# Attention and MoE layer pipeline: deeper softmax lookahead, double-buffered expert rows, and slot ranking and row scatter re-staged across VectorE and GpSimd

A Trainium2 kernel in raw Bass, reviewed for correctness before it was run.

## The reference

~~~python
import numpy as np
import jax
import jax.numpy as jnp
def _softmax(x, axis=-1):
    return jax.nn.softmax(x, axis=axis)
def _gelu(x):
    return jax.nn.gelu(x, approximate=True)
def _silu(x):
    return jax.nn.silu(x)
def _sigmoid(x):
    return jax.nn.sigmoid(x)
def _layernorm(x, axis=-1, eps=1e-05):
    m = jnp.mean(x, axis=axis, keepdims=True)
    v = jnp.var(x, axis=axis, keepdims=True)
    return (x - m) / jnp.sqrt(v + eps)
def _scatter_add(tgt, idx, src, axis=0):
    return tgt.at[idx].add(src)
def _segment_sum(src, seg, n):
    return jax.ops.segment_sum(src, seg, n)
kernel_name = 'mk_seq_preln_d1_jaxref_r8_4e3b61'
def setup_inputs(seed: int=0):
    np.random.seed(seed)
    _w = jnp.asarray
    def _L0_attn_setup():
        import jax, jax.numpy as jnp
        import numpy as np
        T, N, D, H = (128, 32, 128, 128)
        LR = 0.001
        def _recon(params, z):
            W1, b1, W2, b2 = params
            h = jax.nn.gelu(z @ W1.T + b1, approximate=False)
            return z + h @ W2.T + b2
        key = jax.random.key(seed)
        ks = jax.random.split(key, 6)
        sd = 1.0 / np.sqrt(D)
        sh = 1.0 / np.sqrt(H)
        s4 = 1.0 / np.sqrt(H // 4)
        return {'in_seq': jax.random.normal(ks[0], (T, N, D), jnp.float32), 't_k': jax.random.normal(ks[1], (H, D), jnp.float32) * sd, 't_v': jax.random.normal(ks[2], (H, D), jnp.float32) * sd, 't_q': jax.random.normal(ks[3], (H, D), jnp.float32) * sd, 'W1': jax.random.normal(ks[4], (H // 4, H), jnp.float32) * sh, 'b1': jnp.zeros((H // 4,), jnp.float32), 'W2': jax.random.normal(ks[5], (H, H // 4), jnp.float32) * s4, 'b2': jnp.zeros((H,), jnp.float32)}
    _L0_attn_in = _L0_attn_setup()
    def _L0_ffn_setup():
        import math
        import jax
        import jax.numpy as jnp
        import numpy as np
        B, T, D = (1, 256, 128)
        H, KV, DH = (16, 4, 64)
        E, TOPK, DFF = (32, 4, 128)
        WINDOW = 128
        EPS = 1e-05
        ROPE_BASE = 150000.0
        ROPE_SCALE = 32.0
        def _rmsnorm(x, w):
            rms = jax.lax.rsqrt(jnp.mean(x * x, axis=-1, keepdims=True) + EPS)
            return w * (x * rms)
        def _apply_rope(x, sin, cos):
            x1, x2 = (x[..., ::2], x[..., 1::2])
            out = jnp.stack([x1 * cos - x2 * sin, x1 * sin + x2 * cos], axis=-1)
            return out.reshape(x.shape)
        key = jax.random.key(seed)
        ks = jax.random.split(key, 12)
        s = 0.02
        return {'x': jax.random.normal(ks[0], (B, T, D), jnp.float32), 'attn_norm_w': 1.0 + 0.02 * jax.random.normal(ks[1], (D,), jnp.float32), 'ffn_norm_w': 1.0 + 0.02 * jax.random.normal(ks[2], (D,), jnp.float32), 'qkv_w': s * jax.random.normal(ks[3], (D, H * DH + 2 * KV * DH), jnp.float32), 'qkv_b': s * jax.random.normal(ks[4], (H * DH + 2 * KV * DH,), jnp.float32), 'proj_w': s * jax.random.normal(ks[5], (H * DH, D), jnp.float32), 'proj_b': s * jax.random.normal(ks[6], (D,), jnp.float32), 'attn_sink': 0.5 * jax.random.normal(ks[7], (H,), jnp.float32), 'gate_w': s * jax.random.normal(ks[8], (D, E), jnp.float32), 'gate_b': s * jax.random.normal(ks[9], (E,), jnp.float32), 'W_up': s * jax.random.normal(ks[10], (E, D, 2 * DFF), jnp.float32), 'W_down': s * jax.random.normal(ks[11], (E, DFF, D), jnp.float32)}
    _L0_ffn_in = _L0_ffn_setup()
    _d = {'L0_attn_in_seq': _L0_attn_in['in_seq'], 'L0_attn_t_k': _L0_attn_in['t_k'], 'L0_attn_t_v': _L0_attn_in['t_v'], 'L0_attn_t_q': _L0_attn_in['t_q'], 'L0_attn_W1': _L0_attn_in['W1'], 'L0_attn_b1': _L0_attn_in['b1'], 'L0_attn_W2': _L0_attn_in['W2'], 'L0_attn_b2': _L0_attn_in['b2'], 'L0_ffn_attn_norm_w': _L0_ffn_in['attn_norm_w'], 'L0_ffn_ffn_norm_w': _L0_ffn_in['ffn_norm_w'], 'L0_ffn_qkv_w': _L0_ffn_in['qkv_w'], 'L0_ffn_qkv_b': _L0_ffn_in['qkv_b'], 'L0_ffn_proj_w': _L0_ffn_in['proj_w'], 'L0_ffn_proj_b': _L0_ffn_in['proj_b'], 'L0_ffn_attn_sink': _L0_ffn_in['attn_sink'], 'L0_ffn_gate_w': _L0_ffn_in['gate_w'], 'L0_ffn_gate_b': _L0_ffn_in['gate_b'], 'L0_ffn_W_up': _L0_ffn_in['W_up'], 'L0_ffn_W_down': _L0_ffn_in['W_down']}
    _x0 = _d['L0_attn_in_seq']
    _d['L0_attn_in_seq'] = jax.random.normal(jax.random.fold_in(jax.random.key(seed), 1), (16, 256, 128), dtype=_x0.dtype)
    del _x0
    return _d
def reference(L0_attn_in_seq, L0_attn_t_k, L0_attn_t_v, L0_attn_t_q, L0_attn_W1, L0_attn_b1, L0_attn_W2, L0_attn_b2, L0_ffn_attn_norm_w, L0_ffn_ffn_norm_w, L0_ffn_qkv_w, L0_ffn_qkv_b, L0_ffn_proj_w, L0_ffn_proj_b, L0_ffn_attn_sink, L0_ffn_gate_w, L0_ffn_gate_b, L0_ffn_W_up, L0_ffn_W_down):
    def _L0_attn_ref(in_seq, t_k, t_v, t_q, W1, b1, W2, b2):
        import jax, jax.numpy as jnp
        import numpy as np
        T, N, D, H = (128, 32, 128, 128)
        LR = 0.001
        def _recon(params, z):
            W1, b1, W2, b2 = params
            h = jax.nn.gelu(z @ W1.T + b1, approximate=False)
            return z + h @ W2.T + b2
        def loss_fn(params, z, y):
            return jnp.mean((_recon(params, z) - y) ** 2)
        def step(params, x):
            z = x @ t_k.T
            y = x @ t_v.T
            grads = jax.grad(loss_fn)(params, z, y)
            new_params = jax.tree_util.tree_map(lambda p, g: jax.lax.stop_gradient(p - LR * g), params, grads)
            out = _recon(new_params, x @ t_q.T)
            return (new_params, out)
        _, outs = jax.lax.scan(step, (W1, b1, W2, b2), in_seq)
        return outs
    def _L0_ffn_ref(x, attn_norm_w, ffn_norm_w, qkv_w, qkv_b, proj_w, proj_b, attn_sink, gate_w, gate_b, W_up, W_down):
        import math
        import jax
        import jax.numpy as jnp
        import numpy as np
        B, T, D = (1, 256, 128)
        H, KV, DH = (16, 4, 64)
        E, TOPK, DFF = (32, 4, 128)
        WINDOW = 128
        EPS = 1e-05
        ROPE_BASE = 150000.0
        ROPE_SCALE = 32.0
        def _rmsnorm(x, w):
            rms = jax.lax.rsqrt(jnp.mean(x * x, axis=-1, keepdims=True) + EPS)
            return w * (x * rms)
        def _apply_rope(x, sin, cos):
            x1, x2 = (x[..., ::2], x[..., 1::2])
            out = jnp.stack([x1 * cos - x2 * sin, x1 * sin + x2 * cos], axis=-1)
            return out.reshape(x.shape)
        Bx, Tx, Dx = x.shape
        h = _rmsnorm(x, attn_norm_w)
        qkv = h @ qkv_w + qkv_b
        q = qkv[..., :H * DH].reshape(Bx, Tx, H, DH).transpose(0, 2, 1, 3)
        k = qkv[..., H * DH:H * DH + KV * DH].reshape(Bx, Tx, KV, DH).transpose(0, 2, 1, 3)
        v = qkv[..., H * DH + KV * DH:].reshape(Bx, Tx, KV, DH).transpose(0, 2, 1, 3)
        pos = jnp.arange(Tx, dtype=jnp.float32) / ROPE_SCALE
        inv_freq = 1.0 / ROPE_BASE ** (jnp.arange(0, DH, 2, dtype=jnp.float32) / DH)
        freqs = pos[:, None] * inv_freq[None, :]
        sin, cos = (jnp.sin(freqs), jnp.cos(freqs))
        q = _apply_rope(q, sin, cos)
        k = _apply_rope(k, sin, cos)
        rep = H // KV
        k = jnp.repeat(k, rep, axis=1)
        v = jnp.repeat(v, rep, axis=1)
        logits = jnp.einsum('bhqd,bhkd->bhqk', q, k) / math.sqrt(DH)
        i = jnp.arange(Tx)[:, None]
        j = jnp.arange(Tx)[None, :]
        mask = (j > i) | (i - j > WINDOW)
        logits = jnp.where(mask, -jnp.inf, logits)
        lse = jax.nn.logsumexp(logits, axis=-1, keepdims=True)
        denom_log = jnp.logaddexp(lse, attn_sink.reshape(1, H, 1, 1))
        attn = jnp.exp(logits - denom_log)
        y = jnp.einsum('bhqk,bhkd->bhqd', attn, v)
        y = y.transpose(0, 2, 1, 3).reshape(Bx, Tx, H * DH)
        x = x + (y @ proj_w + proj_b)
        h2 = _rmsnorm(x, ffn_norm_w).reshape(Bx * Tx, Dx)
        glogits = h2 @ gate_w + gate_b
        topv, topi = jax.lax.top_k(glogits, TOPK)
        gw = jax.nn.softmax(topv, axis=-1)
        N = Bx * Tx
        combine = jnp.zeros((N, E), x.dtype).at[jnp.arange(N)[:, None], topi].add(gw)
        def body(acc, we):
            wu, wd, ce = we
            ug = h2 @ wu
            u, g = (ug[:, :DFF], ug[:, DFF:])
            return (acc + ce[:, None] * (jax.nn.silu(g) * u @ wd), None)
        y2, _ = jax.lax.scan(body, jnp.zeros_like(h2), (W_up, W_down, combine.T))
        return x + y2.reshape(Bx, Tx, Dx)
    x = L0_attn_in_seq
    x = x + _L0_attn_ref(_layernorm(x, axis=-1), L0_attn_t_k, L0_attn_t_v, L0_attn_t_q, L0_attn_W1, L0_attn_b1, L0_attn_W2, L0_attn_b2)
    x = x + _L0_ffn_ref(_layernorm(x, axis=-1), L0_ffn_attn_norm_w, L0_ffn_ffn_norm_w, L0_ffn_qkv_w, L0_ffn_qkv_b, L0_ffn_proj_w, L0_ffn_proj_b, L0_ffn_attn_sink, L0_ffn_gate_w, L0_ffn_gate_b, L0_ffn_W_up, L0_ffn_W_down)
    return x
_drawn_inputs = setup_inputs
def setup_inputs(seed=0):
    import zlib
    import numpy as np
    out = dict(_drawn_inputs(seed))
    spreads = {'L0_attn_b1': (0.0, 0.1), 'L0_attn_b2': (0.0, 0.1)}
    factors = {'L0_attn_t_k': 8.0,
     'L0_attn_t_v': 8.0,
     'L0_ffn_attn_norm_w': 8.0,
     'L0_ffn_ffn_norm_w': 8.0,
     'L0_ffn_qkv_w': 4.43,
     'L0_ffn_qkv_b': 8.0,
     'L0_ffn_proj_w': 4.651,
     'L0_ffn_proj_b': 6.765,
     'L0_ffn_attn_sink': 8.0,
     'L0_ffn_gate_w': 8.0,
     'L0_ffn_gate_b': 8.0,
     'L0_ffn_W_up': 8.0,
     'L0_ffn_W_down': 8.0}
    for name, (base, spread) in spreads.items():
        noise = np.random.default_rng([zlib.crc32(name.encode()), seed]).standard_normal(out[name].shape)
        drawn = base * np.exp(spread * noise) if base else spread * noise
        out[name] = jnp.asarray(drawn.astype(out[name].dtype))
    for name, factor in factors.items():
        out[name] = (out[name] * factor).astype(out[name].dtype)
    return out
~~~

## The kernel before

This version passed the check below.

Parts that the change does not touch are left out, as marked.

~~~python
from contextlib import ExitStack
import concourse.bass as bass
import concourse.mybir as mybir
F32 = mybir.dt.float32
BF16 = mybir.dt.bfloat16
I32 = mybir.dt.int32
U32 = mybir.dt.uint32
ALU = mybir.AluOpType
ACT = mybir.ActivationFunctionType
AX = mybir.AxisListType
P = 128
SEQS, TOK, D = 16, 256, 128
TPS = TOK // P
TILES = SEQS * TPS
HID = 32
LR = 0.001
GRAD_SCALE = -LR * 2.0 / (TOK * D)
HEADS, KV, DH = 16, 4, 64
PAIRS = HEADS // 2
HALF = DH // 2
QKV = (HEADS + 2 * KV) * DH
UNITS = 12
CHUNKS = 3 * TPS
EXPERTS, TOPK, DFF = 32, 4, 128
EPS = 1e-5
TINY = 1e-30
INV_SQRT_2PI = 0.3989422804014327
REGION = SEQS * TOK + P
MAX_TILES = 160
GROUP = 4
GROUPS = MAX_TILES // GROUP
TAIL = MAX_TILES - SEQS * TOK * TOPK // P
ROWS = EXPERTS * REGION + TAIL * P
def tiles(ap):
    return ap.rearrange("p (t d) -> p t d", t=TPS)
def hold(eng, sem, value, held):
    eng.wait_ge(sem, value)
    eng.sem_inc(held, 1)
def after(eng, sem, value):
    if not isinstance(value, int) or value > 0:
        eng.wait_ge(sem, value)
# ... lines 42 to 50 left out
def program(nc, a, out):
    with ExitStack() as ctx:
        def sb(name, shape, dt=F32):
            return ctx.enter_context(nc.sbuf_tensor(name, shape, dt))
# ... lines 55 to 82 left out
        m["xs"] = nc.dram_tensor("expert_rows", [ROWS, D], F32, kind="Internal").ap()
        m["ys"] = nc.dram_tensor("expert_out", [MAX_TILES * P, D], F32, kind="Internal").ap()
        for n in ("attn_loaded", "moe_loaded", "tail_zeroed"):
            m[n] = ctx.enter_context(nc.semaphore(n))
# ... lines 87 to 91 left out
ATTN_LOADS, MOE_LOADS = 4, 2
def prepare(m):
    nc, a = m["nc"], m["a"]
    with ExitStack() as ctx:
        def sb(name, shape, dt=F32):
            return ctx.enter_context(nc.sbuf_tensor(name, shape, dt))
        def sem(name):
            return ctx.enter_context(nc.semaphore(name))
        NB = QKV + D + EXPERTS
# ... lines 101 to 131 left out
        def _(sp):
# ... lines 133 to 139 left out
            for j in range(TAIL):
                row = EXPERTS * REGION + j * P
                sp.dma_start(m["xs"][row:row + P, :], m["zeros"][:]).then_inc(m["tail_zeroed"], 16)
            sp.wait_ge(loaded, 16 * (len(small) + 1))
        @block.gpsimd
        def _(pool):
            nc.gpsimd.memset(m["zeros"][:], 0.0).then_inc(filled, 1)
            nc.gpsimd.memset(m["neghalf"][:], -0.5)
# ... lines 148 to 173 left out
def layers(m):
    nc, x, ident = m["nc"], m["x"], m["ident"]
    fast, fast2, b1 = m["fast"], m["fast2"], m["b1"]
    with ExitStack() as ctx:
        def sb(name, shape, dt=F32):
            return ctx.enter_context(nc.sbuf_tensor("l_" + name, shape, dt))
        def ps(name):
            return ctx.enter_context(nc.psum_tensor("l_" + name, [P, 512], F32))
# ... lines 182 to 187 left out
        a_tok, expo, tanh, num, den, inv, cdf, apdf, da = (
            sb(n, [P, TPS, HID]) for n in "a_tok expo tanh num den inv cdf apdf da".split())
        warm = sb("warm", [1, 1])
        stats, mv = sb("stats", [P, TPS, 6]), sb("mv", [P, TPS, 2])
        mean_all, rs_all = sb("mean_all", [P, TILES]), sb("rs_all", [P, TILES])
        rs, sq, rms = sb("rs", [P, TPS]), sb("sq", [P, TPS]), sb("rms", [P, TPS])
        hn, hT = sb("hn", [P, TPS, D]), sb("hT", [P, TOK])
        t_cos, t_sin = sb("t_cos", [P, 512]), sb("t_sin", [P, 512])
        qT = sb("qT", [P, 2, PAIRS, TOK])
        kpad = sb("kpad", [P, 2, 2, 2, TOK])
        vv = sb("vv", [P, 2, TPS, KV * DH])
        mx, nm, es, sums, rec = (sb(n, [P, 2, 4]) for n in "mx nm es sums rec".split())
        prob, probT = sb("prob", [P, 2, 512]), sb("probT", [P, 2, 512])
        yT = sb("yT", [P, 2, PAIRS, TOK])
        xx, x2, x2sq, h2 = (sb(n, [P, TPS, D]) for n in "xx x2 x2sq h2".split())
        ss, h2T = sb("ss", [P, TPS]), sb("h2T", [P, TOK])
        glog, top, idx = sb("glog", [P, TPS, EXPERTS]), sb("top", [P, TPS, 8]), sb("idx", [P, TPS, 8], U32)
        idxf, ntop, wsum = sb("idxf", [P, TPS, 8]), sb("ntop", [P, TPS]), sb("wsum", [P, TPS])
        wexp, wrec = sb("wexp", [P, TPS, TOPK]), sb("wrec", [P, TPS])
        hot, prod = sb("hot", [P, TPS, TOPK, EXPERTS]), sb("prod", [P, TPS, TOPK, EXPERTS])
        picked, place = sb("picked", [P, TPS, EXPERTS], BF16), sb("place", [P, TPS, EXPERTS])
        slotf, slot = sb("slotf", [P, TPS, TOPK]), sb("slot", [P, TPS * TOPK], U32)
        score = [ps(f"score{i}") for i in range(3)]
        turned = [ps(f"turned{i}") for i in range(2)]
        side_q, side_f, side_g = ps("side_q"), ps("side_f"), ps("side_g")
        names = (
            "ready stat0 rs0 xn xT_ps xT z_ps zT a_ps aT az_ps a_tok z expo gelu tanh slope apdf sloped "
            "rT_ps rT hr_ps h r dh_ps da g_ps w out_ps x1 "
            "stat small norms hn hn_ps hT qkv_ps cos sin added qk_ps qk_out v_out "
            "s_ps mx nm es_in exped den rec normed t_ps probT y_ps yT "
            "proj_ps xx x2 ss rms2 h2 h2_ps h2T gate_ps glog top w_in wexp wrec idx idxf hot picked rank_ps "
            "place prod slotf slot sent x_sum held_v held_p").split()
        s = {n: ctx.enter_context(nc.semaphore("l_" + n)) for n in names}
        block = ctx.enter_context(nc.Block())
        FIRST, LAST = 4, SEQS - 3
        def live(k):
            return not isinstance(k, int) or 0 <= k < SEQS
        def run(eng, iteration):
            for n in range(FIRST):
                iteration(n, n % 2)
            with eng.Fori(0, (LAST + 1 - FIRST) // 2) as j:
                for par in range(2):
                    iteration(j * 2 + (FIRST + par), par)
            for n in range(LAST + 1, SEQS + 4):
                iteration(n, n % 2)
        def tile_of(q, t):
            return bass.ds(q * TPS + t, 1)
        def at_unit(n, par, u):
            A, p = n - 3, (par + 1) % 2
            if u >= UNITS:
                A, p, u = A + 1, 1 - p, u - UNITS
            elif u < 0:
                A, p, u = A - 1, 1 - p, u + UNITS
            return A, p, u, A * UNITS + (u + 1)
        @block.tensor
        def _(pe):
            mm, tr = nc.tensor.matmul, nc.tensor.transpose
            def bias(dst, c0, c1):
                mm(dst, m["ones_bf"][0:3, :], m["bias3"][:, c0:c1], start=True, stop=False)
            def scores(n, par, u):
                A, ap, u, done = at_unit(n, par, u)
                if not live(A):
                    return
# ... lines 251 to 255 left out
                if u == 6:
                    pe.wait_ge(s["qk_out"], A * CHUNKS + CHUNKS)
                after(pe, s["exped"], done - 3)
                if second:
                    mm(dst[:], m["ident_bf"][:], m["mask2"][:], start=True, stop=False)
# ... lines 261 to 294 left out
            def x_turn(n, par):
                F = n
# ... lines 297 to 303 left out
            def z_products(n, par):
                F, O = n, n - 1
# ... lines 306 to 315 left out
            def a_products(n, par):
                F, O = n, n - 1
# ... lines 318 to 326 left out
            def z_rows(n, par):
                F = n
# ... lines 329 to 337 left out
            def residual_cols(n, par):
                F = n
# ... lines 340 to 346 left out
            def residual_rows(n, par):
                F = n
# ... lines 349 to 359 left out
            def hidden_grad(n, par):
                F = n
# ... lines 362 to 369 left out
            def output(n, par):
                O = n - 1
                if not live(O):
                    return
                after(pe, s["da"], n + 1 if live(n) else 0)
                if not live(n):
                    pe.wait_ge(s["gelu"], n + 1)
                for t in range(TPS):
                    dst, tok = side_f[:, t * P:(t + 1) * P], slice(t * P, (t + 1) * P)
                    mm(dst, xnT[:, 1 - par, tok], m["tqT"][:], start=True, stop=False)
                    ins = mm(dst, hT2[:, 1, tok], fast2[:], start=False, stop=True)
                ins.then_inc(s["out_ps"], 1)
            def gradients(n, par):
                F, B = n, n - 4
                if not live(F):
                    return
                pe.wait_ge(s["da"], F + 1)
                after(pe, s["place"], 3 * (B + 1))
                for t in range(TPS):
                    mm(side_g[:, HID:2 * HID], r[:, t, :], h[:, t, 0:HID], start=(t == 0), stop=(t == TPS - 1))
                for t in range(TPS):
                    mm(side_g[0:HID + 1, P:2 * P], h[:, t, :], r[:, t, :], start=(t == 0), stop=(t == TPS - 1))
                for t in range(TPS):
                    mm(side_g[:, 0:HID], z[:, t, :], da[:, t, :], start=(t == 0), stop=(t == TPS - 1))
                for t in range(TPS):
                    ins = mm(side_g[0:HID, 2 * P:2 * P + 1], da[:, t, :], h[:, t, HID:HID + 1],
                             start=(t == 0), stop=(t == TPS - 1))
                ins.then_inc(s["g_ps"], 1)
            def norm_turn(n, par):
                O = n - 1
# ... lines 400 to 403 left out
                for t in range(TPS):
                    ins = tr(side_f[:, t * P:(t + 1) * P], hn[:, t, :], ident[:])
                ins.then_inc(s["hn_ps"], 1)
            def qkv(n, par, c):
                N = n - 2
# ... lines 409 to 411 left out
                if c == 0:
                    pe.wait_ge(s["hT"], N + 1)
                after(pe, s["qk_out"], N * CHUNKS + c)
                bias(side_q[:], part * 512, (part + 1) * 512)
                mm(side_q[:], hT[:, t * P:(t + 1) * P], m["wqkv"][:, part * 512:(part + 1) * 512],
                   start=False, stop=True).then_inc(s["qkv_ps"], 1)
            def qk_turn(n, par, c):
                N = n - 2
# ... lines 420 to 427 left out
            def project(n, par, t):
                B = n - 4
                cols = slice(t * P, (t + 1) * P)
                bias(side_g[:, cols], QKV, QKV + D)
                for p in range(PAIRS):
                    ins = mm(side_g[:, cols], yT[:, par, p, cols], m["wproj"][:, p, :], start=False,
                             stop=(p == PAIRS - 1))
                ins.then_inc(s["proj_ps"], 1)
            def project_second(n, par):
                B = n - 4
                if not live(B):
                    return
                after(pe, s["w"], 3 * (n if live(n - 1) else 0))
                pe.wait_ge(s["yT"], B * UNITS + UNITS - 1)
                project(n, par, 1)
            def project_first(n, par):
                B = n - 4
                if not live(B):
                    return
                pe.wait_ge(s["yT"], B * UNITS + UNITS)
                project(n, par, 0)
            def h2_turn(n, par):
                B = n - 4
                if not live(B):
                    return
                pe.wait_ge(s["h2"], B * TPS + TPS)
                for t in range(TPS):
                    ins = tr(side_g[:, t * P:(t + 1) * P], h2[:, t, :], ident[:])
                ins.then_inc(s["h2_ps"], 1)
            def gate(n, par):
                B = n - 4
                if not live(B):
                    return
                pe.wait_ge(s["h2T"], B + 1)
                for t in range(TPS):
                    cols = slice(t * EXPERTS, (t + 1) * EXPERTS)
                    bias(side_g[:, cols], QKV + D, QKV + D + EXPERTS)
                    ins = mm(side_g[:, cols], h2T[:, t * P:(t + 1) * P], m["gate"][:], start=False, stop=True)
                ins.then_inc(s["gate_ps"], 1)
            def ranks(n, par):
                B = n - 4
                if not live(B):
                    return
                pe.wait_ge(s["picked"], B * TPS + TPS)
                for t in range(TPS):
                    cols = slice(t * EXPERTS, (t + 1) * EXPERTS)
                    mm(side_g[:, cols], m["ones_bf"][:], m["masksum"][:], start=True, stop=False)
                    if t == 1:
                        mm(side_g[:, cols], m["ones_bf"][:], picked[:, 0, :], start=False, stop=False)
                    ins = mm(side_g[:, cols], m["before"][:], picked[:, t, :], start=False, stop=True)
                ins.then_inc(s["rank_ps"], 1)
            side = {0: [x_turn], 1: [z_products, project_second], 2: [a_products, project_first], 3: [z_rows],
                    5: [residual_cols, h2_turn], 6: [residual_rows, gate], 7: [hidden_grad], 8: [output],
                    9: [ranks], 11: [norm_turn, gradients]}
            def iteration(n, par):
                for u in range(UNITS):
# ... lines 484 to 487 left out
                    if u % 2 == 1:
                        qk_turn(n, par, u // 2)
                    for stage in side.get(u, []):
                        stage(n, par)
                    turn_probs(n, par, u)
            pe.wait_ge(s["ready"], 4)
            pe.wait_ge(m["attn_loaded"], ATTN_LOADS * 16)
            run(pe, iteration)
        @block.vector
        def _(v):
            V = nc.vector
            def softmax(n, par, u):
                A, ap, u0, done = at_unit(n, par, u)
                A1, ap1, u1, done1 = at_unit(n, par, u + 1)
                if live(A):
                    cols = unit(u0)[2]
                    b, w = u0 % 2, cols.stop - cols.start
                    v.wait_ge(s["exped"], done)
                    V.tensor_tensor(sums[:, b, 0:w], sums[:, b, 0:w], es[:, b, 0:w], ALU.add).then_inc(s["den"], 1)
                if live(A1):
                    cols1 = unit(u1)[2]
                    b1_, w1 = u1 % 2, cols1.stop - cols1.start
                    sink = m["negsink"][:, cols1]
                    v.wait_ge(s["s_ps"], done1)
                    V.tensor_reduce(mx[:, b1_, 0:w1], score[u1 % 3][:].rearrange("p (h k) -> p h k", h=w1), AX.X,
                                    ALU.max).then_inc(s["mx"], 1)
                if live(A):
                    v.wait_ge(s["den"], done)
                    V.reciprocal(rec[:, b, 0:w], sums[:, b, 0:w]).then_inc(s["rec"], 1)
                if live(A1):
                    v.wait_ge(s["mx"], done1)
                    V.scalar_tensor_tensor(out=nm[:, b1_, 0:w1], in0=mx[:, b1_, 0:w1], scalar=-0.125, in1=sink,
                                           op0=ALU.mult, op1=ALU.min).then_inc(s["nm"], 1)
                if live(A):
# ... lines 522 to 526 left out
                    ins.then_inc(s["normed"], 1)
                if live(A1):
                    v.wait_ge(s["nm"], done1)
                    V.tensor_tensor(es[:, b1_, 0:w1], nm[:, b1_, 0:w1], sink, ALU.subtract).then_inc(s["es_in"], 1)
            def x_norm(n, par):
                F = n + 1
# ... lines 533 to 538 left out
            def a_bias(n, par):
                F, O = n, n - 1
# ... lines 541 to 546 left out
            def a_rows(n, par):
                F = n
# ... lines 549 to 557 left out
            def slope_pdf(n, par):
                F = n
# ... lines 560 to 571 left out
            def slope_cdf(n, par):
                F = n
# ... lines 574 to 583 left out
            def hidden_grad(n, par):
                F = n
# ... lines 586 to 590 left out
            def output(n, par):
                O = n - 1
# ... lines 593 to 603 left out
            def normed_rows(n, par):
                O = n - 1
                if not live(O):
                    return
                v.wait_ge(s["norms"], O + 1)
                for t in range(TPS):
                    V.tensor_scalar(hn[:, t, :], x[:, tile_of(O, t), :].squeeze(1), mv[:, t, 0:1], rms[:, t:t + 1],
                                    ALU.subtract, ALU.mult).then_inc(s["hn"], 1)
            def update(n, par):
                F = n - 1
# ... lines 614 to 622 left out
            def rope(n, par, c):
                N = n - 2
# ... lines 625 to 629 left out
                src = side_q[:, 0:heads * DH].rearrange("p (h a f) -> p h a f", h=heads, a=2)
                cos = m["rope"][:, t, 0, :][:, None, None, :].broadcast_to([P, heads, 2, HALF])
                sin = m["rope"][:, t, 1, :][:, None, :].broadcast_to([P, heads, HALF])
                dc = t_cos[:, 0:heads * DH].rearrange("p (h a f) -> p h a f", h=heads, a=2)
                dn = t_sin[:, 0:heads * DH].rearrange("p (h a f) -> p h a f", h=heads, a=2)
# ... lines 635 to 638 left out
            def attended(n, par):
                B = n - 4
                if not live(B):
                    return
                after(v, s["x_sum"], B)
                for t in range(TPS):
                    V.tensor_scalar(xx[:, t, :], x[:, tile_of(B, t), :].squeeze(1), mean_all[:, tile_of(B, t)],
                                    rs_all[:, tile_of(B, t)], ALU.subtract, ALU.mult).then_inc(s["xx"], 1)
                v.wait_ge(s["xx"], TPS * B + TPS)
                v.wait_ge(s["proj_ps"], TPS * B + TPS)
                V.tensor_tensor(x2[:], tiles(side_g[:, 0:TOK]), xx[:], ALU.add).then_inc(s["x2"], 1)
                v.wait_ge(s["x2"], B + 1)
                for t in range(TPS):
                    V.tensor_tensor_reduce(out=x2sq[:, t, :], in0=x2[:, t, :], in1=x2[:, t, :], scale=1.0,
                                           scalar=0.0, op0=ALU.mult, op1=ALU.add,
                                           accum_out=ss[:, t:t + 1]).then_inc(s["ss"], 1)
            def h2_rows(n, par):
                B = n - 4
                if not live(B):
                    return
                after(v, s["sent"], B * (TPS * TOPK * 16))
                v.wait_ge(s["rms2"], 2 * B + 2)
                for t in range(TPS):
                    V.tensor_scalar(h2[:, t, :], x2[:, t, :], ss[:, t:t + 1], None, ALU.mult).then_inc(s["h2"], 1)
            def pick(n, par):
                B = n - 4
                if not live(B):
                    return
                v.wait_ge(s["gate_ps"], B + 1)
                V.tensor_copy(glog[:], side_g[:, 0:TPS * EXPERTS].rearrange("p (t e) -> p t e", t=TPS)) \
                    .then_inc(s["glog"], 1)
                hold(v, s["glog"], B + 1, s["held_v"])
                for t in range(TPS):
                    V.max(top[:, t, :], glog[:, t, :]).then_inc(s["top"], 1)
# ... lines 673 to 676 left out
            def one_hot(n, par):
                B = n - 4
# ... lines 679 to 683 left out
                for t in range(TPS):
                    V.tensor_tensor(hot[:, t], m["iota_e"][:, None, :].broadcast_to([P, TOPK, EXPERTS]),
                                    idxf[:, t, 0:TOPK][:, :, None].broadcast_to([P, TOPK, EXPERTS]), ALU.is_equal) \
                        .then_inc(s["hot"], 1)
                v.wait_ge(s["hot"], TPS * B + TPS)
                with nc.allow_low_precision("sums of four 0/1 values, exact in bfloat16"):
                    for t in range(TPS):
                        V.tensor_reduce(picked[:, t, :], hot[:, t].rearrange("p k e -> p e k"), AX.X, ALU.add) \
                            .then_inc(s["picked"], 1)
            def places(n, par):
                B = n - 4
                if not live(B):
                    return
                v.wait_ge(s["rank_ps"], B + 1)
                V.tensor_tensor(place[:], side_g[:, 0:TPS * EXPERTS].rearrange("p (t e) -> p t e", t=TPS),
                                m["base_e"][:, None, :].broadcast_to([P, TPS, EXPERTS]), ALU.add) \
                    .then_inc(s["place"], 1)
                for t in range(TPS):
                    v.wait_ge(s["place"], 3 * B + 1 + t)
                    V.tensor_tensor(m["masksum"][:], m["masksum"][:], picked[:, t, :], ALU.add) \
                        .then_inc(s["place"], 1)
                for t in range(TPS):
                    V.tensor_tensor(prod[:, t], hot[:, t], place[:, t, :][:, None, :]
                                    .broadcast_to([P, TOPK, EXPERTS]), ALU.mult).then_inc(s["prod"], 1)
                v.wait_ge(s["prod"], TPS * B + TPS)
                V.tensor_reduce(slotf[:], prod[:], AX.X, ALU.add).then_inc(s["slotf"], 1)
                v.wait_ge(s["slotf"], B + 1)
                V.tensor_copy(m["slots"][:, bass.ds(B * TPS, TPS), :], slotf[:])
                V.tensor_copy(slot[:].rearrange("p (t k) -> p t k", t=TPS), slotf[:]).then_inc(s["slot"], 1)
                v.wait_ge(s["wexp"], TPS * B + TPS)
                V.reciprocal(wrec[:], wsum[:]).then_inc(s["wrec"], 1)
                v.wait_ge(s["wrec"], B + 1)
                V.tensor_tensor(m["weights"][:, bass.ds(B * TPS, TPS), :], wexp[:],
                                wrec[:, :, None].broadcast_to([P, TPS, TOPK]), ALU.mult)
            side = {0: [update], 2: [a_bias], 3: [attended, a_rows], 4: [h2_rows], 5: [slope_pdf],
                    6: [slope_cdf], 7: [hidden_grad, pick], 8: [one_hot], 9: [output], 10: [normed_rows, places],
                    11: [x_norm]}
            def iteration(n, par):
                for u in range(UNITS):
                    softmax(n, par, u)
                    if u % 2 == 0:
                        rope(n, par, u // 2)
                    for stage in side.get(u, []):
                        stage(n, par)
            V.memset(hT2[HID:HID + 1, :, :], 1.0).then_inc(s["ready"], 1)
            V.tensor_tensor(dkvT[:], m["tkT"][:], m["tvT"][:], ALU.subtract).then_inc(s["ready"], 1)
# ... lines 730 to 734 left out
            v.wait_ge(s["rs0"], 2)
            x_norm(-1, 1)
            run(v, iteration)
        @block.scalar
        def _(act):
            A_ = nc.scalar
            def exps(n, par, u):
                A, ap, u, done = at_unit(n, par, u)
                if not live(A):
                    return
# ... lines 745 to 762 left out
            def take_y(n, par, u):
# ... lines 764 to 768 left out
                if second:
                    A_.copy(yT[:, ap, pairs[0], P:TOK], turned[u % 2][:, 0:P]).then_inc(s["yT"], 1)
                else:
                    A_.copy(yT[:, ap, pairs[0]:pairs[0] + 2, 0:P],
# ... lines 773 to 778 left out
            def zT_out(n, par):
                F, O = n, n - 1
# ... lines 781 to 786 left out
            def gelus(n, par):
                F, O = n, n - 1
# ... lines 789 to 801 left out
            def hT_out(n, par):
                O = n - 1
# ... lines 804 to 806 left out
                act.wait_ge(s["hn_ps"], O + 1)
                A_.activation(hT[:], side_f[:, 0:TOK], ACT.Copy, scale=m["norms"][:, 0:1]).then_inc(s["hT"], 1)
            def v_out(n, par, c):
                N = n - 2
# ... lines 811 to 815 left out
            def qk_out(n, par, c):
                N = n - 2
# ... lines 818 to 831 left out
            def h2T_out(n, par):
                B = n - 4
                if not live(B):
                    return
                act.wait_ge(s["h2_ps"], B + 1)
                A_.activation(h2T[:], side_g[:, 0:TOK], ACT.Copy, scale=m["norms"][:, 1:2]).then_inc(s["h2T"], 1)
            def weights(n, par):
                B = n - 4
# ... lines 840 to 860 left out
        def _(pool):
            g = nc.gpsimd
            def rope_add(n, par, c):
                N = n - 2
                if not live(N):
                    return
                w = (4 if c < 2 else 8) * DH
                pool.wait_ge(s["sin"], 2 * (N * CHUNKS + c) + 2)
                g.tensor_tensor(t_cos[:, 0:w], t_cos[:, 0:w], t_sin[:, 0:w], ALU.add).then_inc(s["added"], 1)
            def norms(n, par):
                O = n - 1
                if not live(O):
                    return
                hold(pool, s["stat"], 4 * O + 4, s["held_p"])
                g.tensor_scalar(rs[:], mv[:, :, 1], EPS, None, ALU.add).then_inc(s["small"], 1)
                g.tensor_copy(mean_all[:, bass.ds(O * TPS, TPS)], mv[:, :, 0])
                pool.wait_ge(s["small"], O * 6 + 1)
                g.tensor_tensor(rs[:], rs[:], m["neghalf"][:, 0:TPS], ALU.pow).then_inc(s["small"], 1)
                pool.wait_ge(s["small"], O * 6 + 2)
                g.tensor_tensor(sq[:], rs[:], rs[:], ALU.mult).then_inc(s["small"], 1)
                g.tensor_copy(rs_all[:, bass.ds(O * TPS, TPS)], rs[:])
                pool.wait_ge(s["small"], O * 6 + 3)
                g.tensor_tensor(sq[:], sq[:], mv[:, :, 1], ALU.mult).then_inc(s["small"], 1)
                hold(pool, s["small"], O * 6 + 4, s["held_p"])
                g.tensor_scalar(sq[:], sq[:], EPS, None, ALU.add).then_inc(s["small"], 1)
                pool.wait_ge(s["small"], O * 6 + 5)
                g.tensor_tensor(sq[:], sq[:], m["neghalf"][:, 0:TPS], ALU.pow).then_inc(s["small"], 1)
                pool.wait_ge(s["small"], O * 6 + 6)
                g.tensor_tensor(rms[:], sq[:], rs[:], ALU.mult).then_inc(s["norms"], 1)
            def rms2(n, par):
                B = n - 4
                if not live(B):
                    return
                hold(pool, s["ss"], B * 2 + 2, s["held_p"])
                g.tensor_scalar(ss[:], ss[:], 1.0 / D, EPS, ALU.mult, ALU.add).then_inc(s["rms2"], 1)
                pool.wait_ge(s["rms2"], 2 * B + 1)
                g.tensor_tensor(ss[:], ss[:], m["neghalf"][:, 0:TPS], ALU.pow).then_inc(s["rms2"], 1)
                xt = x[:, bass.ds(B * TPS, TPS), :]
                g.tensor_tensor(xt, xt, x2[:], ALU.add).then_inc(s["x_sum"], 1)
            def send(n, par):
                B = n - 4
                if not live(B):
                    return
                pool.wait_ge(s["h2"], TPS * B + TPS)
                hold(pool, s["slot"], B + 1, s["held_p"])
                for t in range(TPS):
                    for k in range(TOPK):
                        g.indirect_dma_start(m["xs"], bass.IndirectOffsetOnAxis(
                            ap=slot[:, t * TOPK + k:t * TOPK + k + 1], axis=0), h2[:, t, :], None) \
                            .then_inc(s["sent"], 16)
            side = {3: [rms2], 9: [norms], 11: [send]}
            def iteration(n, par):
                for u in range(UNITS):
                    if u % 2 == 0:
                        rope_add(n, par, u // 2)
                    for stage in side.get(u, []):
                        stage(n, par)
            g.memset(kpad[:], 0.0).then_inc(s["ready"], 1)
            pool.wait_ge(s["stat0"], 2 * TILES)
            g.tensor_scalar(rstd0[:], mv0[:, :, 1], EPS, None, ALU.add).then_inc(s["rs0"], 1)
            pool.wait_ge(s["rs0"], 1)
            g.tensor_tensor(rstd0[:], rstd0[:], m["neghalf"][:], ALU.pow).then_inc(s["rs0"], 1)
            pool.wait_ge(s["rs0"], 2)
            g.memset(rs[:], 0.0).then_inc(s["ready"], 1)
            run(pool, iteration)
            pool.wait_ge(s["sent"], SEQS * TPS * TOPK * 16)
def experts(m):
    nc, ident = m["nc"], m["ident"]
    with ExitStack() as ctx:
        def sb(name, shape, dt=F32):
            return ctx.enter_context(nc.sbuf_tensor(name, shape, dt))
        def sem(name):
            return ctx.enter_context(nc.semaphore("e_" + name))
# ... lines 934 to 948 left out
        p_xy = [ctx.enter_context(nc.psum_tensor(f"e_xy{b}", [P, 512], F32)) for b in range(2)]
        p_h = [ctx.enter_context(nc.psum_tensor(f"e_h{b}", [P, 512], F32)) for b in range(2)]
        p_up = [ctx.enter_context(nc.psum_tensor(f"e_up{b}", [P, GROUP, 2 * DFF], F32)) for b in range(2)]
# ... lines 952 to 956 left out
        N = GROUPS // 2
        @block.sync
        def _(sp):
# ... lines 960 to 962 left out
            with sp.Fori(0, EXPERTS) as e:
                r = sp.value_load(pad_t[0:1, bass.ds(e, 1)], min_val=0, max_val=ROWS - P)
                sp.dma_start(m["xs"][bass.ds(r, P), :], zeros[:]).then_inc(s["padded"], 16)
            sp.wait_ge(s["padded"], EXPERTS * 16)
            sp.wait_ge(m["tail_zeroed"], TAIL * 16)
            def load(g, b):
                for j in range(GROUP):
                    r = sp.value_load(row_t[0:1, bass.ds(g * GROUP + j, 1)], min_val=0, max_val=ROWS - P)
                    sp.dma_start(xt[:, b, j, :], m["xs"][bass.ds(r, P), :]).then_inc(arrived[b], 16)
            load(0, 0)
            load(1, 1)
# ... lines 974 to 979 left out
        @block.gpsimd
        def _(pool):
            nc.gpsimd.memset(place[:], 0.0)
            nc.gpsimd.memset(upto[:], 1.0).then_inc(s["step"], 1)
            pool.wait_ge(s["step"], 1)
            nc.gpsimd.affine_select(out=upto[:], in_=upto[:], compare_op=ALU.is_ge, fill=0.0, base=0,
                                    pattern=[[1, EXPERTS], [-1, EXPERTS]], channel_multiplier=0).then_inc(s["init"], 1)
            g = nc.gpsimd
            pool.wait_ge(s["planned"], 1)
            for e in range(1, EXPERTS):
                g.tensor_scalar(turn[:, e % 2], m["slots"][:], float(e * REGION), jump[:, e - 1:e], ALU.is_ge,
                                ALU.mult).then_inc(s["place"], 1)
                pool.wait_ge(s["place"], 2 * e - 1)
                g.tensor_tensor(place[:], place[:], turn[:, e % 2], ALU.add).then_inc(s["place"], 1)
                pool.wait_ge(s["place"], 2 * e)
            g.tensor_tensor(m["slots"][:], m["slots"][:], place[:], ALU.add)
        @block.vector
        def _(v):
            V = nc.vector
# ... lines 999 to 1039 left out
        def _(act_):
            A = nc.scalar
            act_.wait_ge(s["planned"], 1)
            act_.sem_inc(s["used"], 2)
            with act_.Fori(0, N) as n:
                for b in range(2):
                    act_.wait_ge(s["xT_ps"], 2 * n + b + 1)
                    A.activation(xT[:, b], p_xy[b][:].rearrange("p (j t) -> p j t", j=GROUP), ACT.Copy,
                                 scale=m["norms"][:, 1:2]).then_inc(s["xT"], 1)
                for b in range(2):
                    act_.wait_ge(s["up_ps"], 2 * n + b + 1)
# ... lines 1051 to 1093 left out
def combine(m):
    nc, x = m["nc"], m["x"]
    BUFS = 4
    with ExitStack() as ctx:
        def sb(name, shape, dt=F32):
            return ctx.enter_context(nc.sbuf_tensor(name, shape, dt))
        def sem(name):
            return ctx.enter_context(nc.semaphore("c_" + name))
# ... lines 1102 to 1108 left out
        @block.gpsimd
        def _(pool):
            pool.wait_ge(ready, 1)
            for t in range(TILES):
                b = t % BUFS
                if t >= BUFS:
                    pool.wait_ge(part, TOPK * (t - BUFS + 1))
                for k in range(TOPK):
                    nc.gpsimd.indirect_dma_start(rows[:, b, k, :], None, m["ys"], bass.IndirectOffsetOnAxis(
                        ap=idx[:, t * TOPK + k:t * TOPK + k + 1], axis=0)).then_inc(gathered[b], 16)
        @block.vector
        def _(v):
            V = nc.vector
            V.tensor_copy(idx[:].rearrange("p (t k) -> p t k", t=TILES), m["slots"][:]).then_inc(ready, 1)
            with v.Fori(0, TILES // BUFS) as n:
                for b in range(BUFS):
                    v.wait_ge(gathered[b], (n + 1) * (TOPK * 16))
                    v.wait_ge(written[b], n * 16 + 16)
                    t = n * BUFS + b
                    for k in range(TOPK):
                        base = x[:, bass.ds(t, 1), :].squeeze(1) if k == 0 else acc[:, b, :]
                        if k:
                            v.wait_ge(part, n * (BUFS * TOPK) + b * TOPK + k)
                        V.scalar_tensor_tensor(out=acc[:, b, :], in0=rows[:, b, k, :],
                                               scalar=m["weights"][:, bass.ds(t, 1), k], in1=base,
                                               op0=ALU.mult, op1=ALU.add).then_inc(part, 1)
        @block.sync
        def _(sp):
# ... lines 1137 to 1139 left out
            with sp.Fori(0, TILES // BUFS) as n:
                for b in range(BUFS):
                    sp.wait_ge(part, n * (BUFS * TOPK) + (b + 1) * TOPK)
                    sp.dma_start(out[bass.ds((n * BUFS + b) * P, P), :], acc[:, b, :]).then_inc(written[b], 16)
            for b in range(BUFS):
                sp.wait_ge(written[b], (TILES // BUFS + 1) * 16)
# ... lines 1146 to 1176 left out
def kernel(**inputs):
# ... lines 1178 to 1182 left out
    a = {k[3:]: nc.dram_tensor(k, v.shape, mybir.dt.from_np(v.dtype), kind="ExternalInput").ap()
         for k, v in arrays.items()}
    out = nc.dram_tensor("out_x", [SEQS * TOK, D], F32, kind="ExternalOutput").ap()
# ... lines 1186 to 1189 left out
~~~

## The change

The change takes work off VectorE in the layer pipeline and spreads the expert-row scatter over several units. The softmax maximum and sink terms are prepared two units ahead instead of one. The one-hot product and the running `masksum` move to GpSimd, and `h2` gets two buffers so that the eight indirect DMAs of a sequence can go out two per unit in the following iteration. One more tail iteration drains the last sequence's sends.

~~~diff
--- before.py
+++ after.py
@@ -198,9 +198,10 @@
         vv = sb("vv", [P, 2, TPS, KV * DH])
         mx, nm, es, sums, rec = (sb(n, [P, 2, 4]) for n in "mx nm es sums rec".split())
         prob, probT = sb("prob", [P, 2, 512]), sb("probT", [P, 2, 512])
         yT = sb("yT", [P, 2, PAIRS, TOK])
-        xx, x2, x2sq, h2 = (sb(n, [P, TPS, D]) for n in "xx x2 x2sq h2".split())
+        xx, x2, x2sq = (sb(n, [P, TPS, D]) for n in "xx x2 x2sq".split())
+        h2 = sb("h2", [P, 2, TPS, D])
         ss, h2T = sb("ss", [P, TPS]), sb("h2T", [P, TOK])
         glog, top, idx = sb("glog", [P, TPS, EXPERTS]), sb("top", [P, TPS, 8]), sb("idx", [P, TPS, 8], U32)
         idxf, ntop, wsum = sb("idxf", [P, TPS, 8]), sb("ntop", [P, TPS]), sb("wsum", [P, TPS])
         wexp, wrec = sb("wexp", [P, TPS, TOPK]), sb("wrec", [P, TPS])
@@ -215,9 +216,9 @@
             "rT_ps rT hr_ps h r dh_ps da g_ps w out_ps x1 "
             "stat small norms hn hn_ps hT qkv_ps cos sin added qk_ps qk_out v_out "
             "s_ps mx nm es_in exped den rec normed t_ps probT y_ps yT "
             "proj_ps xx x2 ss rms2 h2 h2_ps h2T gate_ps glog top w_in wexp wrec idx idxf hot picked rank_ps "
-            "place prod slotf slot sent x_sum held_v held_p").split()
+            "place prod masksum slotf slot sent x_sum held_v held_p").split()
         s = {n: ctx.enter_context(nc.semaphore("l_" + n)) for n in names}
         block = ctx.enter_context(nc.Block())
         FIRST, LAST = 4, SEQS - 3
         def live(k):
@@ -227,9 +228,9 @@
                 iteration(n, n % 2)
             with eng.Fori(0, (LAST + 1 - FIRST) // 2) as j:
                 for par in range(2):
                     iteration(j * 2 + (FIRST + par), par)
-            for n in range(LAST + 1, SEQS + 4):
+            for n in range(LAST + 1, SEQS + 5):
                 iteration(n, n % 2)
         def tile_of(q, t):
             return bass.ds(q * TPS + t, 1)
         def at_unit(n, par, u):
@@ -383,9 +384,9 @@
                 F, B = n, n - 4
                 if not live(F):
                     return
                 pe.wait_ge(s["da"], F + 1)
-                after(pe, s["place"], 3 * (B + 1))
+                after(pe, s["place"], B + 1)
                 for t in range(TPS):
                     mm(side_g[:, HID:2 * HID], r[:, t, :], h[:, t, 0:HID], start=(t == 0), stop=(t == TPS - 1))
                 for t in range(TPS):
                     mm(side_g[0:HID + 1, P:2 * P], h[:, t, :], r[:, t, :], start=(t == 0), stop=(t == TPS - 1))
@@ -451,9 +452,9 @@
                 if not live(B):
                     return
                 pe.wait_ge(s["h2"], B * TPS + TPS)
                 for t in range(TPS):
-                    ins = tr(side_g[:, t * P:(t + 1) * P], h2[:, t, :], ident[:])
+                    ins = tr(side_g[:, t * P:(t + 1) * P], h2[:, par, t, :], ident[:])
                 ins.then_inc(s["h2_ps"], 1)
             def gate(n, par):
                 B = n - 4
                 if not live(B):
@@ -497,9 +498,9 @@
         def _(v):
             V = nc.vector
             def softmax(n, par, u):
                 A, ap, u0, done = at_unit(n, par, u)
-                A1, ap1, u1, done1 = at_unit(n, par, u + 1)
+                A1, ap1, u1, done1 = at_unit(n, par, u + 2)
                 if live(A):
                     cols = unit(u0)[2]
                     b, w = u0 % 2, cols.stop - cols.start
                     v.wait_ge(s["exped"], done)
@@ -655,12 +656,12 @@
             def h2_rows(n, par):
                 B = n - 4
                 if not live(B):
                     return
-                after(v, s["sent"], B * (TPS * TOPK * 16))
+                after(v, s["sent"], (B - 1) * (TPS * TOPK * 16))
                 v.wait_ge(s["rms2"], 2 * B + 2)
                 for t in range(TPS):
-                    V.tensor_scalar(h2[:, t, :], x2[:, t, :], ss[:, t:t + 1], None, ALU.mult).then_inc(s["h2"], 1)
+                    V.tensor_scalar(h2[:, par, t, :], x2[:, t, :], ss[:, t:t + 1], None, ALU.mult).then_inc(s["h2"], 1)
             def pick(n, par):
                 B = n - 4
                 if not live(B):
                     return
@@ -697,28 +698,25 @@
                 v.wait_ge(s["rank_ps"], B + 1)
                 V.tensor_tensor(place[:], side_g[:, 0:TPS * EXPERTS].rearrange("p (t e) -> p t e", t=TPS),
                                 m["base_e"][:, None, :].broadcast_to([P, TPS, EXPERTS]), ALU.add) \
                     .then_inc(s["place"], 1)
-                for t in range(TPS):
-                    v.wait_ge(s["place"], 3 * B + 1 + t)
-                    V.tensor_tensor(m["masksum"][:], m["masksum"][:], picked[:, t, :], ALU.add) \
-                        .then_inc(s["place"], 1)
-                for t in range(TPS):
-                    V.tensor_tensor(prod[:, t], hot[:, t], place[:, t, :][:, None, :]
-                                    .broadcast_to([P, TOPK, EXPERTS]), ALU.mult).then_inc(s["prod"], 1)
-                v.wait_ge(s["prod"], TPS * B + TPS)
-                V.tensor_reduce(slotf[:], prod[:], AX.X, ALU.add).then_inc(s["slotf"], 1)
-                v.wait_ge(s["slotf"], B + 1)
-                V.tensor_copy(m["slots"][:, bass.ds(B * TPS, TPS), :], slotf[:])
-                V.tensor_copy(slot[:].rearrange("p (t k) -> p t k", t=TPS), slotf[:]).then_inc(s["slot"], 1)
                 v.wait_ge(s["wexp"], TPS * B + TPS)
                 V.reciprocal(wrec[:], wsum[:]).then_inc(s["wrec"], 1)
+            def slots(n, par):
+                B = n - 4
+                if not live(B):
+                    return
+                v.wait_ge(s["prod"], B + 1)
+                V.tensor_reduce(slotf[:], prod[:], AX.X, ALU.add).then_inc(s["slotf"], 1)
                 v.wait_ge(s["wrec"], B + 1)
                 V.tensor_tensor(m["weights"][:, bass.ds(B * TPS, TPS), :], wexp[:],
                                 wrec[:, :, None].broadcast_to([P, TPS, TOPK]), ALU.mult)
+                v.wait_ge(s["slotf"], B + 1)
+                V.tensor_copy(slot[:].rearrange("p (t k) -> p t k", t=TPS), slotf[:]).then_inc(s["slot"], 1)
+                V.tensor_copy(m["slots"][:, bass.ds(B * TPS, TPS), :], slotf[:])
             side = {0: [update], 2: [a_bias], 3: [attended, a_rows], 4: [h2_rows], 5: [slope_pdf],
                     6: [slope_cdf], 7: [hidden_grad, pick], 8: [one_hot], 9: [output], 10: [normed_rows, places],
-                    11: [x_norm]}
+                    11: [x_norm, slots]}
             def iteration(n, par):
                 for u in range(UNITS):
                     softmax(n, par, u)
                     if u % 2 == 0:
@@ -896,24 +894,37 @@
                 pool.wait_ge(s["rms2"], 2 * B + 1)
                 g.tensor_tensor(ss[:], ss[:], m["neghalf"][:, 0:TPS], ALU.pow).then_inc(s["rms2"], 1)
                 xt = x[:, bass.ds(B * TPS, TPS), :]
                 g.tensor_tensor(xt, xt, x2[:], ALU.add).then_inc(s["x_sum"], 1)
-            def send(n, par):
-                B = n - 4
-                if not live(B):
-                    return
-                pool.wait_ge(s["h2"], TPS * B + TPS)
-                hold(pool, s["slot"], B + 1, s["held_p"])
-                for t in range(TPS):
-                    for k in range(TOPK):
-                        g.indirect_dma_start(m["xs"], bass.IndirectOffsetOnAxis(
-                            ap=slot[:, t * TOPK + k:t * TOPK + k + 1], axis=0), h2[:, t, :], None) \
-                            .then_inc(s["sent"], 16)
-            side = {3: [rms2], 9: [norms], 11: [send]}
+            def spread(n, par):
+                B = n - 4
+                if not live(B):
+                    return
+                pool.wait_ge(s["place"], B + 1)
+                g.tensor_tensor(prod[:], hot[:], place[:, :, None, :].broadcast_to([P, TPS, TOPK, EXPERTS]),
+                                ALU.mult).then_inc(s["prod"], 1)
+                for t in range(TPS):
+                    after(pool, s["masksum"], TPS * B + t)
+                    g.tensor_tensor(m["masksum"][:], m["masksum"][:], picked[:, t, :], ALU.add) \
+                        .then_inc(s["masksum"], 1)
+            def send(n, par, i):
+                B = n - 5
+                if not live(B):
+                    return
+                if i == 0:
+                    pool.wait_ge(s["h2"], TPS * B + TPS)
+                    hold(pool, s["slot"], B + 1, s["held_p"])
+                for c in range(2 * i, 2 * i + 2):
+                    t, k = c // TOPK, c % TOPK
+                    g.indirect_dma_start(m["xs"], bass.IndirectOffsetOnAxis(
+                        ap=slot[:, c:c + 1], axis=0), h2[:, 1 - par, t, :], None).then_inc(s["sent"], 16)
+            side = {3: [rms2], 9: [norms], 10: [spread]}
             def iteration(n, par):
                 for u in range(UNITS):
                     if u % 2 == 0:
                         rope_add(n, par, u // 2)
+                    if u < TPS * TOPK // 2:
+                        send(n, par, u)
                     for stage in side.get(u, []):
                         stage(n, par)
             g.memset(kpad[:], 0.0).then_inc(s["ready"], 1)
             pool.wait_ge(s["stat0"], 2 * TILES)
~~~

## The check

The check is the build for the chip, then a run in the instruction-level simulator with its race detector on. The run must end, and the outputs must be finite and agree with the reference within bounds. The ways it can end:

A. it passes
B. a data race: two accesses to the same memory (SBUF, PSUM or DRAM) that nothing orders, a PSUM bank conflict among them
C. a semaphore race: a wait that different increments can meet, or an increment or clear that is not ordered with a wait and can change what the wait sees
D. deadlock or hang: instructions wait on each other for ever, whether the build finds the cycle, the simulator stops, or the run times out
E. NaN or inf turns up in an output or on the way
F. wrong values: finite, but they differ from the reference by more than the check allows
G. a read of memory that was never written or still holds another tile's data, or an access out of bounds
H. the build refuses the kernel: no space, an operand or instruction that the hardware rules do not allow, or a check of the builder such as low-precision accumulation
I. the chip stops the program with an error

## The review, before the run

**Trip range of the delayed send (least trusted).** `send` now uses `B = n - 5`, guarded only by `if not live(B): return`. `live` is `not isinstance(k, int) or 0 <= k < SEQS`, so any loop expression counts as live. `run` unrolls n = 0..3 and enters `Fori` at `FIRST = 4`, which the change leaves alone.

FIRST = 4 was exactly right for `n - 4`. The new stage is one sequence later. On the first trip j = 0, par = 0, n is 4 as an expression and B is -1, and nothing skips it.

- `pool.wait_ge(s["h2"], TPS * B + TPS)` waits for 0 and passes.
- `hold(pool, s["slot"], B + 1, ...)` waits for 0 and passes.
- In units 0 to 3, eight `indirect_dma_start` calls take row indices from `slot[:, c:c + 1]`. The first write of `slot` is in `slots`, VectorE unit 11 of this same iteration.
- The source is `h2[:, 1 - par]`, which is half 1. That half is first written at n = 5, unit 4.

The indices are therefore bytes never written. A NaN pattern read as U32 is far beyond ROWS, so the scatter is also out of bounds. The tail was extended to `SEQS + 5`, but the head was not extended to match.

**Counts on `sent`.** The phantom batch adds 128. The final wait for `SEQS * TPS * TOPK * 16` would then pass one batch early, as would every `h2_rows` wait.

Even without the phantom, `(B - 1) * 128` is awaited at unit 4, after batch B-1 was issued in units 0 to 3 on the same semaphore. Increments of the newer batch can meet the wait meant for the older one.

At n = 4 the same expression is -128 in a register, because `after` drops only Python integers. Whether that passes is doubtful. It lies at VectorE unit 4, later than Pool's unit 0.

**`slot` reuse.** It is still single. VectorE rewrites it in unit 11 after `prod`, which follows the sends on Pool in program order. No `sent` wait covers that batch, so if the offset read belongs to the DMA this is a second race.

**Softmax lookahead.** Units u and u+2 share `b`.
- `es` is rewritten after the `den` wait.
- `nm` is rewritten after `exped` of unit u.
- `rec` reads `sums` before `nm` of u+2 is released.
- The order inside the function therefore holds.

VectorE in unit u now needs `s_ps` of u+2 before it issues `normed` of u. That is free of deadlock only if TensorE issues `scores` two units ahead, at the head of its unit. Those lines are left out. Three `score` banks and `done - 3` suggest that it does. The visible TensorE stages wait on VectorE work of the same or an earlier unit: `h2` 4→5, `da` 7→8, `picked` 8→9, `hn` 10→11, `place` 10→11.

**GpSimd work.**
- `prod` and `masksum` wait on `place`, now one increment per sequence. `gradients` was changed to `B + 1` to match.
- `masksum` gives two increments per sequence against `TPS * B + t`.
- TensorE's `ranks` reads `masksum` a sequence later, behind later Pool work such as `added`. Pool's write follows `rank_ps` through `place`.
- `hot` is reused only after VectorE's `prod` wait, and `prod` only after Pool's wait for the next sequence's `place`, which VectorE issues after its reduce of `prod`.
- `picked` is rewritten after `rms2` of the next iteration, which follows the adds on Pool.
- No GpSimd operand is in PSUM.

**Other points found safe.**
- `h2` parity: the writer and `h2_turn` use `par`, and the send one iteration later uses `1 - par`, which is correct for B ≥ 0.
- At n = 20 only `send` is live.
- The extra SBUF is 1 KiB per partition.
- The arithmetic is unchanged, and small integer counts stay exact.

The first bad event is Pool's unit 0 of n = 4. It comes before the suspect VectorE wait and before any later race.

Chances: A 2%, B 8%, C 7%, D 10%, E 3%, F 3%, G 61%, H 3%, I 3%.

Forecast: G

## The result

The version read memory that it had not written, or went out of bounds.

~~~text
RuntimeError: Attempt to read data for sbuf tensor l_slot (id: 106) accessed memory that's uninitialized
~~~

## The repair

A later version passed the same check. Against the failing version:

~~~diff
--- before.py
+++ after.py
@@ -214,19 +214,19 @@
         names = (
             "ready stat0 rs0 xn xT_ps xT z_ps zT a_ps aT az_ps a_tok z expo gelu tanh slope apdf sloped "
             "rT_ps rT hr_ps h r dh_ps da g_ps w out_ps x1 "
             "stat small norms hn hn_ps hT qkv_ps cos sin added qk_ps qk_out v_out "
             "s_ps mx nm es_in exped den rec normed t_ps probT y_ps yT "
             "proj_ps xx x2 ss rms2 h2 h2_ps h2T gate_ps glog top w_in wexp wrec idx idxf hot picked rank_ps "
             "place prod masksum slotf slot sent x_sum held_v held_p").split()
         s = {n: ctx.enter_context(nc.semaphore("l_" + n)) for n in names}
         block = ctx.enter_context(nc.Block())
-        FIRST, LAST = 4, SEQS - 3
+        FIRST, LAST = 6, SEQS - 3
         def live(k):
             return not isinstance(k, int) or 0 <= k < SEQS
         def run(eng, iteration):
             for n in range(FIRST):
                 iteration(n, n % 2)
             with eng.Fori(0, (LAST + 1 - FIRST) // 2) as j:
                 for par in range(2):
                     iteration(j * 2 + (FIRST + par), par)
             for n in range(LAST + 1, SEQS + 5):
@@ -705,18 +705,19 @@
                 B = n - 4
                 if not live(B):
                     return
                 v.wait_ge(s["prod"], B + 1)
                 V.tensor_reduce(slotf[:], prod[:], AX.X, ALU.add).then_inc(s["slotf"], 1)
                 v.wait_ge(s["wrec"], B + 1)
                 V.tensor_tensor(m["weights"][:, bass.ds(B * TPS, TPS), :], wexp[:],
                                 wrec[:, :, None].broadcast_to([P, TPS, TOPK]), ALU.mult)
                 v.wait_ge(s["slotf"], B + 1)
+                after(v, s["sent"], B * (TPS * TOPK * 16))
                 V.tensor_copy(slot[:].rearrange("p (t k) -> p t k", t=TPS), slotf[:]).then_inc(s["slot"], 1)
                 V.tensor_copy(m["slots"][:, bass.ds(B * TPS, TPS), :], slotf[:])
             side = {0: [update], 2: [a_bias], 3: [attended, a_rows], 4: [h2_rows], 5: [slope_pdf],
                     6: [slope_cdf], 7: [hidden_grad, pick], 8: [one_hot], 9: [output], 10: [normed_rows, places],
                     11: [x_norm, slots]}
             def iteration(n, par):
                 for u in range(UNITS):
                     softmax(n, par, u)
                     if u % 2 == 0:
~~~

## Which parts matter

Each of these was run through the same check:

- only the part of the repair at lines 223 to 223 (from `FIRST, LAST = 4, SEQS - 3`) of the failing version: failed with a data race ("RaceCondition: Single-core race (core 0) / WRITE(l_slot) without proper synchronization with prior op READ(l_slot) that updates l_sent to 16, but this WRITE only waited on l_sent >= 0. / Prior Instruction I-8656 :  PL DMACopy out=[dt.float32@expert_rows_set:[[128, 139264], [1, 128]]] in=[dt.float32@l_h2_set:[[512, 128], [1, 128]], dt.uint32@l_slot_set:[[8, 128], [1, 1]], R[Pool_last_index_8654]] queue=qPoolDynamic mode=Copy oob_is_err=True cce_op=AluOpType.bypass single_packet=False ant_dge_precooked=False  update:S[l_sent]+=16")
- only the part of the repair at lines 714 to 714 (from `V.tensor_copy(slot[:].rearrange("p (t k) -> p t k", t=TPS), slotf[:]).`) of the failing version: read memory that it had not written, or went out of bounds, as before

## Why

**Two faults.** The change leaves two separate faults, and the check stops at the first.

**The unwritten read.** `send` was moved one iteration later, to `B = n - 5`. Its only guard is `if not live(B): return`. `live` is `not isinstance(k, int) or 0 <= k < SEQS`, so it tests Python integers and accepts every loop expression.

`run` unrolls `for n in range(FIRST)` and then builds `iteration(j * 2 + (FIRST + par), par)` with `FIRST, LAST = 4, SEQS - 3`. For stages at `n - 4` this works, since the first loop trip has B = 0. For `n - 5`, the trip with j = 0 and par = 0 has n = 4 and B = -1, and nothing skips it.

On that trip Pool reaches `send` in unit 0. The wait `TPS * B + TPS` is 0 and the `hold` on `B + 1` is 0, so neither holds it back. The indirect DMA then takes its offset from `slot[:, c:c + 1]`.

No earlier write of `slot` is possible. Its only writer is `slots` on VectorE, which first waits `v.wait_ge(s["prod"], B + 1)`. `prod` is incremented by `spread`, which Pool issues in unit 10, after the sends of units 0 to 3 in its own queue. So `slot` is unwritten whatever the timing, and the tool names `l_slot`. The source half `h2[:, 1 - par]` is half 1, which is also still unwritten.

**The single `slot` buffer.** The old `h2_rows` waited for `B * (TPS * TOPK * 16)` on `sent` before the iteration's later `slot` write. That one wait guarded both `h2` and `slot`. The change gave `h2` two halves and relaxed the wait to `(B - 1) * (TPS * TOPK * 16)`, while `slot` stayed single.

With B = 1 (n = 5), the sends of sequence 0 go out on Pool in units 0 to 3, and VectorE rewrites `slot` in unit 11. VectorE has then waited only for (1 - 1) * 128 = 0. The run with the first part alone reports this: the prior op "updates l_sent to 16, but this WRITE only waited on l_sent >= 0".

**The repair.** Each part alone fails and the two together pass, so both are needed.

- `FIRST = 6` unrolls n = 0 to 5. At n = 4, B is the integer -1 and `send` returns. At n = 5, B is 0. The loop covers n = 6 to 13 in four trips of two, so the count is even and `par` still equals n % 2. A value of 5 would swap the parity and, with 9 // 2 = 4 trips, drop n = 13 (not run).
- `after(v, s["sent"], B * (TPS * TOPK * 16))` in `slots` makes VectorE wait until batches 0 to B - 1 have landed before it overwrites their offsets.

Both are cures. Clearing `slot` with a memset would only silence the first message (not run). Eight stray DMAs of 128 rows each would still be issued, and `sent` would run 128 ahead.

By reading, the second part also closes a counting doubt. Batch B - 1 needs `slot` at B, and that increment now follows the wait for batches 0 to B - 2. Increments of a newer batch can therefore no longer meet the relaxed `h2_rows` wait early.

**Lines that do not matter.** The softmax lookahead, the move of `prod` and `masksum` to GpSimd, the `place` count and the tail `SEQS + 5` are unchanged in the passing version.

**Not settled.** No run shows what a wait for (0 - 1) * 128 = -128, built from a loop expression in `h2_rows`, would have done. No run shows whether the mixed `sent` increments would have been reported on their own.

## On a chip

Yes for the first fault, by the code: the stray batch could scatter rows to whatever offsets the leftover bytes name and, if it completes, push `sent` 128 too high, so later waits and the final drain could pass one batch early; an invalid address can also abort the DMA, as the Trainium skill's "Debugging Trainium Hangs" page says. For the `slot` overwrite only the race detector's report is shown, and nothing shown says when the chip reads the offsets.

## The review in hindsight

The forecast was right, and the deciding step was "On the first trip j = 0, par = 0, n is 4 as an expression and B is -1, and nothing skips it." It came from setting the new `n - 5` against a `live` that accepts every expression and a `FIRST` that the change did not touch. The two waits were then worked out to 0.

The review also found the second fault: "`slot` reuse. It is still single." It left this conditional on whether the offset read belongs to the DMA. The run with `FIRST` alone answers that: the detector counts `l_slot` among the DMA's inputs.

One claim went past the evidence. The statement "the scatter is also out of bounds" assumes that the NaN fill would be used as an index. The simulator refused the read itself.

## What to carry to other kernels

When a stage is moved one iteration later in a software pipeline, check the unrolled head as well as the tail: a guard that tests only Python integers does not protect the first trips of a runtime loop. Put the loop's first index into the new stage offset and work out each wait there; a wait for 0 protects nothing. When a wait is relaxed because one buffer was doubled, list every other buffer that the wait also guarded, and check that some wait still covers each of them. Check too whether increments of a newer batch on the same semaphore can meet the relaxed wait; doubling a buffer does not remove that.
